# A change to a kernel

A Trainium2 kernel in raw Bass. Each change is traced through the code before it is run; then its result is given, and at the end why.

## The inputs

From the reference program:

~~~python
kernel_name = 'mk_seq_postln_d2_jaxref_r8_988a43'
~~~

The reference program's inputs, by name, type and shape:

~~~text
L0_attn_x: float32 [2, 1024, 256]
L0_attn_w_qkv: float32 [768, 256]
L0_attn_w_out: float32 [256, 256]
L0_attn_b_out: float32 [256]
L0_ffn_w_gate: int8 [256, 1024]
L0_ffn_w_up: int8 [256, 1024]
L0_ffn_w_down: int8 [1024, 256]
L0_ffn_s_gate: float32 [1024]
L0_ffn_s_up: float32 [1024]
L0_ffn_s_down: float32 [256]
L1_attn_wqkv: float32 [768, 256]
L1_attn_wg: float32 [256, 256]
L1_attn_wo: float32 [256, 256]
L1_attn_gn_weight: float32 [4]
L1_attn_gn_bias: float32 [4]
L1_ffn_gate_w: float32 [64, 256]
L1_ffn_experts_w1: float32 [64, 176, 256]
L1_ffn_experts_w2: float32 [64, 256, 176]
L1_ffn_shared_gate_up: float32 [704, 256]
L1_ffn_shared_down: float32 [256, 352]
~~~

## The kernel

This version passes the check below. Parts that the changes do not touch are left out, as marked.

~~~python
from contextlib import ExitStack
import concourse.bass as bass
from concourse import mybir
F32 = mybir.dt.float32
BF16 = mybir.dt.bfloat16
F16 = mybir.dt.float16
I8 = mybir.dt.int8
I32 = mybir.dt.int32
U32 = mybir.dt.uint32
ALU = mybir.AluOpType
ACT = mybir.ActivationFunctionType
AX = mybir.AxisListType
P = 128
BATCH, SEQ, E = 2, 1024, 256
TOK = BATCH * SEQ
KT = E // P
NT = TOK // P
CH = 512
NCH = TOK // CH
EPS = 1e-5
# ... lines 21 to 23 left out
GROUPS = BATCH * H0 // G0
KTS = SEQ // P
QC = SEQ // CH
# ... lines 27 to 31 left out
def scope(nc, ctx, tag):
    made = []
    def sb(name, shape, dt=F32):
        return ctx.enter_context(nc.sbuf_tensor(f"{tag}_{name}", shape, dt))
    def ps(name, shape=(P, CH), dt=F32):
        return ctx.enter_context(nc.psum_tensor(f"{tag}_{name}", list(shape), dt))
    def sem(name):
        made.append(nc.alloc_semaphore(f"{tag}_{name}"))
        return made[-1]
# ... lines 41 to 46 left out
def attend(nc, a, keep):
    with ExitStack() as ctx:
        sb, ps, sem = scope(nc, ctx, "attn")
        x, x_t, ident, ident_bf, o_tok = (keep[n] for n in ("x", "x_t", "ident", "ident_bf", "o_tok"))
        QT = CH // P
        QB = CH // 32
        NB = G0 * QT
        UNITS = GROUPS * QC
        STEPS = UNITS * KTS
# ... lines 56 to 81 left out
        total = [sb("total0", [P, QB]), keep["total"]]
# ... lines 83 to 105 left out
        coef_in, totalled, inverted, sum_chain, summed, combined = (sem(n) for n in (
# ... lines 107 to 130 left out
        def _(sp):
            def save(n):
                c, m = blocks[n]
                qk, half, b, cc = m // 2, m % 2, c // QC, c % QC
# ... lines 135 to 210 left out
        def _(pool):
            done = 0
# ... lines 213 to 280 left out
                pool.tensor_scalar(f["w_up"][:, p, j], f["raw_up"][:, j],
                                   (1.0 / X_SCALE, 1.0 / (X_SCALE * REST_SCALE))[p], None, ALU.mult).then_inc(cast, 1)
# ... lines 283 to 297 left out
        def _(pe):
# ... lines 299 to 322 left out
            def score(n):
# ... lines 324 to 328 left out
                bank = free_slot(slot["score", n])
# ... lines 330 to 334 left out
            def turn_neg(m):
                bank = free_slot(slot["neg", m])
# ... lines 337 to 488 left out
MT = INTER // P
LAG = 1
TC = CH // P
HALVES = 2
# ... lines 493 to 499 left out
def front_views(front):
    small = HALVES * 2 * KT * INTER // 2
    return dict(
        w_up=front[:, 0:small].bitcast(F16).rearrange("p (h j k n) -> p h j k n", h=HALVES, j=2, k=KT),
# ... lines 504 to 509 left out
def norm_parts(makers, keep, turn=True, tag=""):
    sb, ps, sem = makers
    norm = dict(x=keep["x"], x_t=keep["x_t"], ident=keep["ident"], half=keep["neg_half"],
                turn_ps=[ps(f"turn{k}") for k in range(KT)] if turn else None,
                stats=sb(tag + "ln_stats", [P, NT, 6]), mv=sb(tag + "ln_mv", [P, NT, 2]),
                var=sb(tag + "ln_var", [P, NT]), rstd=sb(tag + "ln_rstd", [P, NT]))
    for name in ("summed", "stat", "aggr", "var_in", "rstd_in", "normed", "turned", "kept"):
        norm[name] = sem(name)
    return norm
def norm_add(dve, norm, t, y):
    x = norm["x"]
    return dve.tensor_tensor(x[:, t], y, x[:, t], ALU.add).then_inc(norm["summed"], 1)
def norm_measure(dve, norm, c):
    stats, mv = norm["stats"], norm["mv"]
    for t in range(c * TC, (c + 1) * TC):
        dve.wait_ge(norm["summed"], t + 1)
        dve.bn_stats(stats[:, t], norm["x"][:, t]).then_inc(norm["stat"], 1)
    for t in range(c * TC, (c + 1) * TC):
        dve.wait_ge(norm["stat"], t + 1)
        dve.bn_aggr(mv[:, t], stats[:, t]).then_inc(norm["aggr"], 1)
    dve.wait_ge(norm["aggr"], (c + 1) * TC)
    dve.tensor_scalar(norm["var"][:, c * TC:(c + 1) * TC], mv[:, c * TC:(c + 1) * TC, 1], EPS, None,
                      ALU.add).then_inc(norm["var_in"], 1)
def norm_root(pool, norm, c):
    pool.wait_ge(norm["var_in"], c + 1)
    pool.tensor_tensor(norm["rstd"][:, c * TC:(c + 1) * TC], norm["var"][:, c * TC:(c + 1) * TC],
                       norm["half"][:, 0:TC], ALU.pow).then_inc(norm["rstd_in"], 1)
def norm_scale(dve, norm, c):
    x, mv, rstd = norm["x"], norm["mv"], norm["rstd"]
    dve.wait_ge(norm["rstd_in"], c + 1)
    for t in range(c * TC, (c + 1) * TC):
        dve.tensor_scalar(x[:, t], x[:, t], mv[:, t, 0:1], rstd[:, t:t + 1],
                          ALU.subtract, ALU.mult).then_inc(norm["normed"], 1)
# ... lines 543 to 556 left out
def out_ffn(nc, a, keep):
    with ExitStack() as ctx:
        sb, ps, sem = scope(nc, ctx, "ffn0")
        x_t, o_tok = keep["x_t"], keep["o_tok"]
        f = front_views(keep["front"])
        w_out, w_up, s_up, s_down = (f[n] for n in ("w_out", "w_up", "s_up", "s_down"))
        w_down = sb("w_down", [P, MT, E], BF16)
        prod, pv_t, coef, total = (keep[n] for n in ("prod", "pv_t", "coef", "total"))
        QB = CH // 32
# ... lines 566 to 577 left out
        g_ps = [ps(f"g{i}") for i in range(2)]
        u_ps = [ps(f"u{i}") for i in range(2)]
# ... lines 580 to 582 left out
        gated, upped, silu, fuse, made, scaled = (sem(n) for n in (
            "gated", "upped", "silu", "fuse", "made", "scaled"))
        first = norm_parts((sb, ps, lambda n: sem("first_" + n)), dict(keep), turn=False, tag="first_")
        norm = norm_parts((sb, ps, sem), keep)
# ... lines 587 to 593 left out
        at = {use: n for n, use in enumerate(uses)}
# ... lines 595 to 649 left out
        def _(pe):
# ... lines 651 to 655 left out
            def out(t):
                c = t // TC
                pe.wait_ge(o_turned, KT * (c + 1))
                bank = y_bank("out", t)
# ... lines 660 to 674 left out
            def down(c):
                for t in range(c * TC, (c + 1) * TC):
                    bank = y_bank("down", t)
# ... lines 678 to 710 left out
        def _(act):
            def high(n):
# ... lines 713 to 718 left out
                act.activation(fused[c % 2][0][:, n % MT], stage[n % 3], ACT.Copy).then_inc(high_in, 1)
            def mid(n):
                act.wait_ge(left_in, n + 1)
                act.activation(fused[n // MT % 2][1][:, n % MT], left[n % 2], ACT.Copy).then_inc(mid_in, 1)
            act.activation(w_down[:], f["raw_down"], ACT.Copy).then_inc(cast, 1)
            norm_keep(act, first, 0)
            for c in range(NCH + 2):
                if c < NCH:
                    for m in range(MT):
                        n = c * MT + m
                        act.wait_ge(gated, n + 1)
                        if n >= 2:
                            act.wait_ge(fuse, n - 1)
                        act.activation(gate[n % 2][:], g_ps[n % 2][:], ACT.Silu,
                                       scale=s_up[:, 0, m:m + 1]).then_inc(silu, 1)
# ... lines 734 to 748 left out
        def _(dve):
# ... lines 750 to 761 left out
            def split_piece(c, i):
                k, step = divmod(i, 3)
                parts, chunk = x_parts[c % 2], x_t[:, k, c * CH:(c + 1) * CH]
                done = KT * c + k
                if step == 0:
                    dve.wait_ge(first["kept"], KT * (c + 1))
                    if c >= 2:
                        dve.wait_ge(upped, (c - 1) * MT)
                    dve.tensor_scalar(parts[:, 0, k], chunk, X_SCALE, None, ALU.mult).then_inc(split, 1)
                elif step == 1:
                    dve.wait_ge(split, HALVES * done + 1)
                    dve.scalar_tensor_tensor(out=x_rest[:, k], in0=chunk, scalar=X_SCALE, in1=parts[:, 0, k],
                                             op0=ALU.mult, op1=ALU.subtract).then_inc(halved, 1)
                else:
                    dve.wait_ge(halved, done + 1)
                    dve.tensor_scalar(parts[:, 1, k], x_rest[:, k], REST_SCALE, None, ALU.mult).then_inc(split, 1)
            def close(c):
                for t in range(c * TC, (c + 1) * TC):
                    dve.wait_ge(made, t + 1)
                    if t >= 2:
                        dve.wait_ge(norm["summed"], t - 1)
                    dve.tensor_tensor(y_sb[t % 2][:], y_ps[at["down", t] % 2][:, 0:E], s_down, ALU.mult
                                      ).then_inc(scaled, 1)
                    dve.wait_ge(scaled, t + 1)
                    norm_add(dve, norm, t, y_sb[t % 2][:])
                norm_measure(dve, norm, c)
                norm_scale(dve, norm, c)
# ... lines 789 to 801 left out
            for c in range(NCH + 1):
                if c < NCH:
                    for m in range(MT):
                        n = c * MT + m
                        dve.wait_ge(upped, n + 1)
                        dve.wait_ge(silu, n + 1)
# ... lines 808 to 811 left out
                        dve.scalar_tensor_tensor(out=stage[n % 3], in0=u_ps[n % 2][:],
                                                 scalar=s_up[:, 1, m:m + 1], in1=gate[n % 2][:],
                                                 op0=ALU.mult, op1=ALU.mult).then_inc(fuse, 1)
# ... lines 815 to 833 left out
def retention_tables():
# ... lines 835 to 839 left out
    scale = base[None, :] ** ((t - SEQ // 2) / 512.0)[:, None]
    scale = np.concatenate([scale, scale], axis=-1)
# ... lines 842 to 853 left out
def retention(nc, a, keep):
    with ExitStack() as ctx:
        sb, ps, sem = scope(nc, ctx, "ret")
        x_t, w, tab, gn, loaded = (keep[n] for n in ("x_t", "ret_w", "ret_tab", "gn", "ret_loaded"))
# ... lines 858 to 872 left out
        s_ps = ps("s", (P, 2, CH))
        r_ps = [ps(f"r{i}") for i in range(2)]
        norm = norm_parts((sb, ps, sem), keep, turn=False)
# ... lines 876 to 884 left out
        applied, weighed, made = (sem(n) for n in ("applied", "weighed", "made"))
# ... lines 886 to 915 left out
        def _(pool):
# ... lines 917 to 926 left out
            for n, (c, side, m) in enumerate(rot):
                pool.wait_ge(rot_read, 2 * n + 2)
                pool.wait_ge(sin_done, n + 1)
                pool.tensor_tensor(qk_t[:, side, m, c * CH:(c + 1) * CH], cos_part[:, n % 3], sin_part[:, n % 3],
                                   ALU.add).then_inc(rot_done, 1)
            for b in range(BATCH):
                pool.wait_ge(gvar, b + 1)
                pool.tensor_tensor(gtmp[:, b, 3], gtmp[:, b, 2], norm["half"][:, 0:KT], ALU.pow).then_inc(gpow, 1)
# ... lines 935 to 937 left out
        def _(pe):
# ... lines 939 to 943 left out
            def project(n):
                c, side, m = rot[n]
                bank = free_bank("rot", n)
# ... lines 947 to 950 left out
            def project_v(t):
                bank = free_bank("v", t)
# ... lines 953 to 956 left out
            def turn_k(t):
                bank = free_bank("k", t)
# ... lines 959 to 962 left out
            def states(b):
                for n in range(STATES):
                    t = b * KTS + n
                    if n % 4 == 0:
                        bank = free_bank("state", 2 * b + n // 4)
# ... lines 968 to 975 left out
            def gate(n):
                c, m = gates[n]
                bank = free_bank("gate", n)
# ... lines 979 to 1010 left out
            def out(t):
                pe.wait_ge(weighed, KT * (t // TC + 1))
                if t >= 2:
                    pe.wait_ge(norm["summed"], t - 1)
# ... lines 1015 to 1059 left out
        def _(act):
            def apply(b):
                act.wait_ge(gcoef, b + 1)
                for c in range(b * QC, (b + 1) * QC):
                    for m in range(KT):
                        at = ret[:, m, c * CH:(c + 1) * CH]
                        act.activation(at, at, ACT.Identity, scale=gtmp[:, b, 4, m:m + 1],
                                       bias=gtmp[:, b, 5, m:m + 1]).then_inc(applied, 1)
            for b in range(BATCH):
                first = b * KTS
                for t in range(first, first + KTS):
                    act.wait_ge(v_made, t + 1)
                    act.activation(v[:, t], a_ps[slot["v", t] % len(a_ps)][:, 0:E], ACT.Copy).then_inc(v_in, 1)
# ... lines 1073 to 1078 left out
                for n in range(b * QC * KT, (b + 1) * QC * KT):
                    c, m = gates[n]
                    act.wait_ge(g_made, n + 1)
                    act.activation(mish[:, m, c * CH:(c + 1) * CH], a_ps[slot["gate", n] % len(a_ps)][:],
                                   ACT.Copy).then_inc(g_done, 1)
                if b:
                    apply(b - 1)
                for t in range(first, first + KTS):
                    act.wait_ge(ret_made, t + 1)
                    act.activation(ret[:, :, t * P:(t + 1) * P], r_ps[t % 2][:, 0:KT * P].rearrange(
                        "p (m t) -> p m t", m=KT), ACT.Copy).then_inc(ret_in, 1)
                    if t % KTS < 3 * QC:
                        step, cc = (t % KTS) // QC, t % QC
                        c = b * QC + cc
                        at = soft[:, :, cc * CH:(cc + 1) * CH]
                        act.wait_ge((g_low, g_exp, g_ln)[step], c + 1)
                        if step == 0:
                            act.activation(at, at, ACT.Exp).then_inc(g_exp, 1)
                        elif step == 1:
                            act.activation(at, at, ACT.Ln, bias=1.0).then_inc(g_ln, 1)
                        else:
                            act.activation(at, at, ACT.Tanh).then_inc(g_tanh, 1)
# ... lines 1101 to 1104 left out
        def _(dve):
            swap = [i ^ 1 for i in range(32)]
            def rotate(n):
                c, side, m = rot[n]
                cc = c % QC
                bank = a_ps[slot["rot", n] % len(a_ps)]
# ... lines 1111 to 1113 left out
                dve.stream_shuffle(sin_part[:, n % 3], bank[:], swap).then_inc(rot_read, 1)
                dve.tensor_tensor(cos_part[:, n % 3], bank[:],
                                  tab[:, side, 0, m, cc * CH:(cc + 1) * CH], ALU.mult).then_inc(rot_read, 1)
                dve.wait_ge(rot_read, 2 * n + 2)
                dve.tensor_tensor(sin_part[:, n % 3], sin_part[:, n % 3],
                                  tab[:, side, 1, m, cc * CH:(cc + 1) * CH], ALU.mult).then_inc(sin_done, 1)
            def sum_states(b):
                for n in range(STATES):
# ... lines 1122 to 1124 left out
                    bank = a_ps[slot["state", 2 * b + n // 4] % len(a_ps)]
                    for r in (0, D1):
                        got = bank[r:r + D1, n % 4 * P:(n % 4 + 1) * P].rearrange("p (m d) -> p m d", m=KT)
# ... lines 1128 to 1133 left out
            def mask(t):
# ... lines 1135 to 1137 left out
                dve.tensor_tensor(masked[t % 2][:], s_ps[:, :, 0:KT * P].rearrange("p i (m t) -> p i m t", m=KT),
                                  causal[:].unsqueeze(1).to_broadcast([P, 2, KT, P]), ALU.mult).then_inc(mask_done, 1)
            def moments(b):
                dve.wait_ge(ret_in, KTS * (b + 1))
                for m in range(KT):
                    for c in range(QC):
                        at = b * SEQ + c * CH
                        dve.bn_stats(gstat[:, m, c], ret[:, m, at:at + CH]).then_inc(gstats, 1)
                dve.wait_ge(gstats, KT * QC * (b + 1))
                for m in range(KT):
                    dve.bn_aggr(gmv[:, b, m], gstat[:, m].rearrange("p a b -> p (a b)")).then_inc(gchain, 1)
                dve.wait_ge(gchain, 8 * b + 2)
                dve.tensor_tensor(gtmp[:, b, 0], gmv[:, b, :, 0], gmv[:, b, :, 0], ALU.mult).then_inc(gchain, 1)
                dve.wait_ge(gchain, 8 * b + 3)
                dve.tensor_tensor(gmv[:, b, :, 1], gmv[:, b, :, 1], gtmp[:, b, 0], ALU.add).then_inc(gmoment, 1)
            def coefficients(b):
                g = gtmp[:, b]
                dve.wait_ge(ggroup, b + 1)
                got = s_ps[:, 0, 0:2 * KT].rearrange("p (a b) -> p a b", b=2)
                dve.tensor_copy(g[:, 1], got[:, :, 0]).then_inc(gchain, 1)
                dve.wait_ge(gchain, 8 * b + 4)
                dve.tensor_tensor(g[:, 0], g[:, 1], g[:, 1], ALU.mult).then_inc(gchain, 1)
                dve.wait_ge(gchain, 8 * b + 5)
                dve.tensor_tensor(g[:, 2], got[:, :, 1], g[:, 0], ALU.subtract).then_inc(gchain, 1)
                dve.wait_ge(gchain, 8 * b + 6)
                dve.tensor_scalar(g[:, 2], g[:, 2], 0.0, EPS, ALU.max, ALU.add).then_inc(gvar, 1)
                dve.wait_ge(gpow, b + 1)
                dve.tensor_tensor(g[:, 4], g[:, 3], gn[:, 0], ALU.mult).then_inc(gchain, 1)
                dve.wait_ge(gchain, 8 * b + 7)
                dve.tensor_tensor(g[:, 0], g[:, 1], g[:, 4], ALU.mult).then_inc(gchain, 1)
                dve.wait_ge(gchain, 8 * b + 8)
                dve.tensor_tensor(g[:, 5], gn[:, 1], g[:, 0], ALU.subtract).then_inc(gcoef, 1)
# ... lines 1170 to 1175 left out
            def close_mish(c):
                dve.wait_ge(g_tanh, c + 1)
                at = mish[:, :, c * CH:(c + 1) * CH]
                dve.tensor_tensor(at, at, soft[:, :, c % QC * CH:(c % QC + 1) * CH], ALU.mult).then_inc(mish_done, 1)
            def weigh(n):
# ... lines 1181 to 1183 left out
                at = ret[:, m, c * CH:(c + 1) * CH]
                dve.tensor_tensor(at, at, mish[:, m, c * CH:(c + 1) * CH], ALU.mult).then_inc(weighed, 1)
# ... lines 1186 to 1188 left out
            def add(c):
# ... lines 1190 to 1195 left out
            for b in range(BATCH):
# ... lines 1197 to 1209 left out
                if b:
                    add_tile(TC - 1)
                    norm_measure(dve, norm, 0)
# ... lines 1213 to 1216 left out
            norm_scale(dve, norm, 0)
            add(1)
            for n in range(QC * KT, 2 * QC * KT):
                weigh(n)
            norm_measure(dve, norm, 1)
            norm_scale(dve, norm, 1)
            for c in range(2, NCH):
                add(c)
                norm_measure(dve, norm, c)
                norm_scale(dve, norm, c)
EXPERTS, TOP, WIDE = 64, 6, 176
HALF = WIDE // 2
# ... lines 1229 to 1238 stand in the diff
    with ExitStack() as ctx:
        sb, ps, sem = scope(nc, ctx, "route")
        x, x_t = keep["x"], keep["x_t"]
        weight, dst_i, tok_i, mask, owner, ident = (keep[n] for n in (
            "weight", "dst_i", "tok_i", "mask", "owner", "ident"))
        slot_i = sb("slot_i", [P, NT, TOP], I32)
# ... lines 1245 to 1249 left out
        expo = sb("expo", [P, NT, TOP])
# ... lines 1251 to 1255 left out
        k_rows = sb("k_rows", [P, TOP - 1])
        zeros = sb("zeros", [P, (TOP - 1) * FULL], F16)
# ... lines 1258 to 1260 left out
        sums = sb("sums", [P, NT + 1, EXPERTS], BF16)
        before = sb("before", [P, P], BF16)
# ... lines 1263 to 1270 left out
        slot = sb("slot", [P, NT, TOP])
        low_i, high_i = sb("low_i", [P, NT, TOP], I32), sb("high_i", [P, NT, TOP], I32)
        low, high = sb("low", [P, NT, TOP]), sb("high", [P, NT, TOP])
        HOTS = 16
        hot_low = sb("hot_low", [P, HOTS, P], F16)
        hot_high = sb("hot_high", [P, HOTS, FULL], F16)
        first_k = sb("first_k", [P, FULL])
        tok_f = sb("tok_f", [P, FULL])
        k_at = sb("k_at", [P, TOP, FULL])
        k_sum = sb("k_sum", [P, FULL])
        size = sb("size", [P, EXPERTS])
        passed = sb("passed", [P, 2, 2, EXPERTS - 1])
        bound = sb("bound", [P, 2, 2])
        spread = sb("spread", [TILES // 2, 4, TILES // 2])
        above = sb("above", [P, TILES])
        turns = sb("turns", [P, 2])
# ... lines 1287 to 1292 stand in the diff
        b_ps = ps("b")
        w_r_in, x_out = sem("w_r_in"), sem("x_out")
        consts, lg_made, lg_in, best_in, bi_in, vc = (sem(n) for n in (
            "consts", "lg_made", "lg_in", "best_in", "bi_in", "vc"))
        exp_in, placed, counted, based, owned, owner_out, owner_in = (sem(n) for n in (
            "exp_in", "placed", "counted", "based", "owned", "owner_out", "owner_in"))
        split, hot_low_in, hot_in, hot_used = (sem(n) for n in ("split", "hot_low_in", "hot_in", "hot_used"))
        spread_in, bounded, tok_in = sem("spread_in"), sem("bounded"), sem("tok_in")
        PER_BANK = CH // EXPERTS
        pairs = [(t, k) for t in range(NT) for k in range(TOP)]
        A_VC = 8 + TOP - 1 + NT
        block = ctx.enter_context(nc.Block())
# ... lines 1305 to 1310 stand in the diff
            sp.wait_ge(owner_out, 16)
            sp.dma_start(owner[:], a["owners"].rearrange("(o n) -> o n", o=1)).then_inc(owner_in, 16)
            sp.wait_ge(owner_in, 16)
            sp.wait_ge(x_out, 16)
        @block.gpsimd
        def _(pool):
            done = 0
            def ordered(instruction):
                nonlocal done
                instruction.then_inc(consts, 1)
                done += 1
                pool.wait_ge(consts, done)
# ... lines 1323 to 1333 left out
            ordered(pool.iota(k_rows[:], pattern=[[TOK, TOP - 1]], base=0, channel_multiplier=0,
                              allow_small_or_imprecise_dtypes=True))
            ordered(pool.memset(before[:], 1.0))
            ordered(pool.memset(below[:], 1.0))
            ordered(pool.affine_select(out=before[:], in_=before[:], compare_op=ALU.is_gt, fill=0.0,
                                       base=0, pattern=[[1, P]], channel_multiplier=-1))
            ordered(pool.affine_select(out=below[:, 0], in_=below[:, 0], compare_op=ALU.is_gt, fill=0.0,
                                       base=0, pattern=[[1, EXPERTS]], channel_multiplier=-1))
# ... lines 1342 to 1347 stand in the diff
                    pool.wait_ge(hot_used, n - HOTS + 1)
                pool.tensor_scalar(hot_low[:, n % HOTS], iota[:, 0:P], low[:, t, k:k + 1], None,
# ... lines 1350 to 1361 stand in the diff
            for t in range(NT):
                out = l_ps[t // PER_BANK][:, t % PER_BANK * EXPERTS:(t % PER_BANK + 1) * EXPERTS]
                pe.matmul(out, before[:], member[:, t], start=True, stop=False)
                mm = pe.matmul(out, ones[:], sums[:, t], start=False, stop=True)
            mm.then_inc(placed, 1)
            pe.matmul(m_ps[0:EXPERTS, 0:1], sums[:, NT], ones[:, 0:1], start=True, stop=True).then_inc(counted, 1)
# ... lines 1368 to 1384 stand in the diff
                act.wait_ge(lg_made, PER_BANK * (i + 1))
                act.activation(logit[:, i * PER_BANK:(i + 1) * PER_BANK], l_ps[i][:].rearrange(
# ... lines 1387 to 1392 stand in the diff
            def chain(instruction):
                nonlocal steps
                instruction.then_inc(vc, 1)
                steps += 1
                dve.wait_ge(vc, steps)
# ... lines 1398 to 1407 left out
            chain(dve.tensor_tensor(expo[:], best[:, :, 0:TOP], best[:, :, 0:1].to_broadcast([P, NT, TOP]),
                                    ALU.subtract))
# ... lines 1410 to 1446 left out
            dve.tensor_tensor(spread[:], ident[0:TILES // 2, 0:TILES // 2].unsqueeze(1)
                              .to_broadcast([TILES // 2, 4, TILES // 2]),
                              bound[0:TILES // 2].rearrange("p a i -> p (a i)").unsqueeze(2)
                              .to_broadcast([TILES // 2, 4, TILES // 2]), ALU.mult).then_inc(spread_in, 1)
# ... lines 1451 to 1464 left out
            for n, (t, k) in enumerate(pairs):
                if n >= HOTS:
                    dve.wait_ge(hot_used, n - HOTS + 1)
                if n % 2 == 0:
                    dve.tensor_scalar(hot_low[:, n % HOTS], iota[:, 0:P], low[:, t, k:k + 1], None, ALU.is_equal)
                dve.tensor_scalar(hot_high[:, n % HOTS], iota[:, 0:FULL], high[:, t, k:k + 1], token[:, t:t + 1],
                                  ALU.is_equal, ALU.mult).then_inc(hot_in, 1)
# ... lines 1472 to 1474 left out
            dve.scalar_tensor_tensor(out=mask[:].rearrange("p (q i) -> p q i", i=2), in0=high_end, scalar=lane[:, 0:1],
                                     in1=above[:].rearrange("p (q i) -> p q i", i=2), op0=ALU.is_gt, op1=ALU.mult)
            dve.wait_ge(hot_used, len(pairs))
            most = m_ps[:, 0:(TOP - 1) * FULL].rearrange("p (k j) -> p k j", k=TOP - 1)
            last = t_ps[:, 2 * P:2 * P + FULL]
            chain(dve.tensor_reduce(first_k[:], most.rearrange("p k j -> p j k"), AX.X, ALU.add))
            chain(dve.scalar_tensor_tensor(out=tok_f[:], in0=first_k[:], scalar=-1.0, in1=last, op0=ALU.add, op1=ALU.add))
            dve.tensor_copy(tok_i[:], tok_f[:]).then_inc(tok_in, 1)
            chain(dve.scalar_tensor_tensor(out=k_at[:, 0:TOP - 1], in0=most, scalar=0.0,
                                           in1=k_rows[:].unsqueeze(2).to_broadcast([P, TOP - 1, FULL]),
                                           op0=ALU.is_gt, op1=ALU.mult))
            chain(dve.tensor_scalar(k_at[:, TOP - 1], last, 0.0, float((TOP - 1) * TOK), ALU.is_gt, ALU.mult))
            chain(dve.tensor_reduce(k_sum[:], k_at[:].rearrange("p k j -> p j k"), AX.X, ALU.add))
            chain(dve.tensor_tensor(dst_i[:], k_sum[:], tok_f[:], ALU.add))
            dve.wait_ge(tok_in, 1)
def experts(nc, a, keep):
    with ExitStack() as ctx:
# ... lines 1492 to 1526 stand in the diff
        padded = sem("padded")
        turned, tile_in, xt_in, h_made, h_in, y_made, y_in = (sem(n) for n in (
            "turned", "tile_in", "xt_in", "h_made", "h_in", "y_made", "y_in"))
        block = ctx.enter_context(nc.Block())
        @block.sync
        def _(sp):
            sp.wait_ge(padded, 2 + B)
            for b in range(STEPS):
                n = b % B
                e = sp.value_load(owner[0:1, b:b + 1], min_val=0, max_val=EXPERTS - 1)
                if b >= B:
# ... lines 1538 to 1563 stand in the diff
                if t >= RB:
                    pool.wait_ge(turned, t - RB + 1)
                pool.indirect_dma_start(rows[t % RB], None, a["x_rows"], bass.IndirectOffsetOnAxis(
                    ap=tok_i[:, t:t + 1], axis=0)).then_inc(rows_in[t % RB], 16)
            def scatter(t):
                pool.wait_ge(y_in, t + EXPERTS)
                pool.indirect_dma_start(a["y_rows"], bass.IndirectOffsetOnAxis(ap=dst_i[:, t:t + 1], axis=0),
                                        sums[:, t % RING], None).then_inc(y_out[t % YB], 16)
            for t in range(LEAD):
                gather(t)
            for b in range(STEPS):
                if b + LEAD < FULL:
                    gather(b + LEAD)
                if b >= EXPERTS:
                    scatter(b - EXPERTS)
            scatter(FULL - 1)
            for n in range(RB):
# ... lines 1581 to 1588 stand in the diff
            def turn(t):
                pe.wait_ge(rows_in[t % RB], 16 * (t // RB + 1))
                if t >= 2:
                    pe.wait_ge(tile_in, t - 1)
                for k in range(KT):
                    mm = pe.transpose(xt_ps[t % 2][:, k * P:(k + 1) * P], rows[t % RB][:, k * P:(k + 1) * P], ident[:])
                mm.then_inc(turned, 1)
            def up(b):
                n = b % B
                pe.wait_ge(w_in[n], 32 * (b // B + 1))
                pe.wait_ge(xt_in, b + 1)
                if b >= 2:
                    pe.wait_ge(h_in, b - 1)
                for j in range(2):
                    for k in range(KT):
                        mm = pe.matmul(h_ps[b % 2][0:HALF, j * P:(j + 1) * P], w1[n][:, k, j], xt[b % XB][:, 0, k],
                                       start=(k == 0), stop=(k == KT - 1))
                mm.then_inc(h_made, 1)
            def down(b):
                pe.wait_ge(h_in, b + 1)
                if b >= 2:
                    pe.wait_ge(y_in, b - 1)
                for j in range(2):
                    mm = pe.matmul(y_ps[b % 2][:, 0:E], ht[b % 2][:, j], w2[b % B][:, j], start=(j == 0), stop=(j == 1))
                mm.then_inc(y_made, 1)
            turn(0)
            turn(1)
            for b in range(STEPS):
                if b + 2 < FULL:
                    turn(b + 2)
                up(b)
# ... lines 1620 to 1653 stand in the diff
                act.wait_ge(turned, t + 1)
                if t >= RING:
                    act.wait_ge(xt_in, t - RING + EXPERTS)
                act.activation(tiles[:, t % RING], xt_ps[t % 2][:, 0:KT * P].rearrange("p (k t) -> p k t", k=KT),
                               ACT.Copy).then_inc(tile_in, 1)
            def take_tile(b):
                at = act.value_load(owner[0:1, 2 * P + b:2 * P + b + 1], min_val=0, max_val=RING - 1)
                act.wait_ge(tile_in, min(b + 1, FULL))
                if b >= XB:
                    act.wait_ge(h_made, b - XB + 1)
                act.activation(xt[b % XB][:], tiles[:, bass.ds(at, 1)], ACT.Copy).then_inc(xt_in, 1)
            def silu_tile(b):
# ... lines 1666 to 1668 left out
                act.activation(ht[b % 2][0:HALF], h_ps[b % 2][0:HALF, 0:2 * P].rearrange(
                    "p (j t) -> p j t", j=2), ACT.Silu).then_inc(h_in, 1)
            act.wait_ge(padded, 2 + B)
            keep_tile(0)
            take_tile(0)
            keep_tile(1)
            for b in range(STEPS):
                if b + 1 < STEPS:
                    take_tile(b + 1)
# ... lines 1678 to 1690 stand in the diff
                dve.memset(m[:], 0.0).then_inc(padded, 1)
            def clear(t):
                if t >= RING:
                    dve.wait_ge(y_out[(t - RING) % YB], 16 * ((t - RING) // YB + 1))
                dve.memset(sums[:, t % RING], 0.0).then_inc(cleared, 1)
            clear(0)
            clear(1)
            for b in range(STEPS):
                at = dve.value_load(owner[0:1, 2 * P + b:2 * P + b + 1], min_val=0, max_val=RING - 1)
                if b + 2 < FULL:
                    clear(b + 2)
                dve.wait_ge(cleared, min(b + 1, FULL))
                dve.wait_ge(y_made, b + 1)
                if b >= 1:
                    dve.wait_ge(y_in, b)
# ... lines 1706 to 1745 stand in the diff
        keep = dict(keep, weight=sb("weight", [P, NT, TOP]), dst_i=sb("dst_i", [P, FULL], I32), mask=sb("mask", [P, TILES]),
                    tok_i=sb("tok_i", [P, FULL], I32), owner=sb("owner", [1, 4 * P], I32))
        route(nc, a, keep)
        experts(nc, a, keep)
def program(nc, a, out, stages=9):
    with ExitStack() as ctx:
        sb, ps, sem = scope(nc, ctx, "keep")
        keep = dict(x=sb("x", [P, NT, E]), x_t=sb("x_t", [P, KT, TOK]), ident=sb("ident", [P, P]),
                    ident_bf=sb("ident_bf", [P, P], BF16), neg_half=sb("neg_half", [P, NT]))
        if stages >= 0:
            with ExitStack() as own:
# ... lines 1757 to 1762 left out
                with ExitStack() as first:
                    sb2 = scope(nc, first, "l0b")[0]
                    keep.update(front=sb2("front", [P, FRONT]), prod=sb2("prod", [P, KTS, CH // 32, D0]),
                                pv_t=sb2("pv_t", [P, KTS, CH // 32, 2 * D0]), coef=sb2("coef", [P, CH // 32, KTS]),
                                total=sb2("total", [P, CH // 32]))
# ... lines 1768 to 1776 left out
def store(nc, a, keep, out):
    with ExitStack() as ctx:
        sb, ps, sem = scope(nc, ctx, "store")
        stored = sem("stored")
        block = ctx.enter_context(nc.Block())
        @block.sync
        def _(sp):
            for c in range(NCH):
                sp.dma_start(out.rearrange("(t p) n -> p t n", p=P)[:, c * TC:(c + 1) * TC],
                             keep["x"][:, c * TC:(c + 1) * TC]).then_inc(stored, 16)
            sp.wait_ge(stored, 16 * NCH)
# ... lines 1788 to 1830 left out
def scratch(nc, a):
# ... lines 1832 to 1835 left out
    a["y_rows"] = nc.dram_tensor("y_rows", (Y_ROWS, E), F32, kind="Internal").ap()
~~~

## The check

Each version is built for the chip and then run in the instruction-level simulator with its race detector on. The run must end, and the outputs must be finite and agree with the reference within bounds. A version can fail by a data race, a semaphore race, a deadlock, NaN or inf, wrong values, a read of memory that it has not written, or a refusal by the build. The simulator fills memory that was never written with NaN and refuses most reads of bytes that still belong to an earlier tile. The race detector takes semaphore waits and drains, with what follows from them, as order. Queue order serves between TensorE's matmuls and transposes, except in the row-tile case below; on another engine it does not order a compute instruction's write after an earlier compute instruction's read, whatever the distance. It also counts as data races, when nothing orders them, two engines on one PSUM bank and 32-partition quadrant, reads included; two matmuls from different row tiles of one tiling mode into one bank and quadrant; and two Pool instructions in which different Q7 cores both read or both write the same 16 partitions, the cores being counted from each operand's start partition. A wait on an engine's compute instruction covers its earlier compute instructions. Most reads of SBUF or PSUM bytes last written under another tensor's name are refused, padding included.

## Change 1, to the kernel above

~~~diff
--- before.py
+++ after.py
@@ -1229,10 +1229,13 @@
 HPAD = 96
 SHARED = 2 * WIDE
 SH_TILES = (128, 128, 96)
+ST = len(SH_TILES)
 FULL = TOK * TOP // P
 STEPS = FULL + EXPERTS - 1
 TILES = STEPS + 1
 RING = 70
+TAKEN = range(TOP - 4, TOP)
+NORM = ((0, 4), (4, 8), (8, 12), (12, 15), (15, 16))
 Y_ROWS = TOP * TOK
 assert sum(SH_TILES) == SHARED
 def route(nc, a, keep):
@@ -1287,6 +1290,15 @@
         past = sb("past", [P, 2, EXPERTS - 1])
         owner_f, owner_i = sb("owner_f", [P, 2, 2]), sb("owner_i", [P, 2, 2], I32)
         tile_f = sb("tile_f", [P, 2])
+        w_up = sb("w_up", [P, KT, 2 * SHARED])
+        w_down = sb("w_down", [P, ST, E])
+        sh_gate = [sb(f"sh_gate{i}", [P, CH]) for i in range(2)]
+        sh_up = [sb(f"sh_up{i}", [P, CH]) for i in range(2)]
+        sh_h = [sb(f"sh_h{i}", [P, ST, CH]) for i in range(NCH)]
+        g_ps, u_ps, s_ps = ps("g"), ps("u"), ps("s")
+        sh_in, gated, upped, silu, u_in, fuse, sh_made, sh_kept = (sem(n) for n in (
+            "sh_in", "gated", "upped", "silu", "u_in", "fuse", "sh_made", "sh_kept"))
+        UNITS = NCH * ST
         l_ps = [ps(f"l{i}") for i in range(2)]
         m_ps = ps("m")
         t_ps = ps("t")
@@ -1305,6 +1317,9 @@
         @block.sync
         def _(sp):
             sp.dma_start(w_r[:], a["w_router"].rearrange("(k p) n -> p k n", p=P)).then_inc(w_r_in, 16)
+            sp.dma_start(w_up[:], a["w_sh_up"].rearrange("(k p) n -> p k n", p=P)).then_inc(sh_in, 16)
+            for m, width in enumerate(SH_TILES):
+                sp.dma_start(w_down[0:width, m], a["w_sh_down"][m * P:m * P + width]).then_inc(sh_in, 16)
             sp.dma_start(a["x_rows"].rearrange("(t p) n -> p t n", p=P), x[:]).then_inc(x_out, 16)
             sp.wait_ge(owned, 1)
             sp.dma_start(a["owners"].rearrange("(j p a) -> p j a", p=P, j=2), owner_i[:]).then_inc(owner_out, 16)
@@ -1342,6 +1357,12 @@
             ordered(pool.affine_select(out=below[:, 1], in_=below[:, 1], compare_op=ALU.is_ge, fill=0.0,
                                        base=0, pattern=[[1, EXPERTS]], channel_multiplier=-1))
             ordered(pool.memset(sums[:, 0], 0.0))
+            for n in range(UNITS):
+                width = SH_TILES[n % ST]
+                pool.wait_ge(silu, n + 1)
+                pool.wait_ge(u_in, n + 1)
+                pool.tensor_tensor(sh_h[n // ST][0:width, n % ST], sh_gate[n % 2][0:width], sh_up[n % 2][0:width],
+                                   ALU.mult).then_inc(fuse, 1)
             pool.wait_ge(split, 1)
             for n, (t, k) in list(enumerate(pairs))[1::2]:
                 if n >= HOTS:
@@ -1350,12 +1371,35 @@
                                    ALU.is_equal).then_inc(hot_low_in, 1)
         @block.tensor
         def _(pe):
+            def shared_up(n):
+                width, at = SH_TILES[n % ST], slice(n // ST * CH, (n // ST + 1) * CH)
+                for j, (bank, free, done) in enumerate(((g_ps, silu, gated), (u_ps, u_in, upped))):
+                    if n:
+                        pe.wait_ge(free, n)
+                    for k in range(KT):
+                        col = j * SHARED + n % ST * P
+                        mm = pe.matmul(bank[0:width, :], w_up[:, k, col:col + width], x_t[:, k, at],
+                                       start=(k == 0), stop=(k == KT - 1))
+                    mm.then_inc(done, 1)
+            def shared_down(t):
+                if t >= 2:
+                    pe.wait_ge(sh_kept, t - 1)
+                pe.wait_ge(fuse, (t // TC + 1) * ST)
+                out = s_ps[:, t % 2 * E:(t % 2 + 1) * E]
+                pe.matmul(out, ident[:], x[:, t], start=True, stop=False)
+                for m, width in enumerate(SH_TILES):
+                    mm = pe.matmul(out, sh_h[t // TC][0:width, m, t % TC * P:(t % TC + 1) * P], w_down[0:width, m],
+                                   start=False, stop=(m == ST - 1))
+                mm.then_inc(sh_made, 1)
             pe.wait_ge(w_r_in, 16)
             for t in range(NT):
                 for k in range(KT):
                     mm = pe.matmul(l_ps[t // PER_BANK][:, t % PER_BANK * EXPERTS:(t % PER_BANK + 1) * EXPERTS],
                                    x_t[:, k, t * P:(t + 1) * P], w_r[:, k], start=(k == 0), stop=(k == KT - 1))
                 mm.then_inc(lg_made, 1)
+            pe.wait_ge(sh_in, 16 * (1 + ST))
+            for n in range(5):
+                shared_up(n)
             pe.wait_ge(consts, 14)
             pe.wait_ge(vc, A_VC)
             pe.wait_ge(lg_in, 2)
@@ -1368,17 +1412,27 @@
             pe.wait_ge(vc, A_VC + 1)
             pe.matmul(t_ps[:, 0:2 * EXPERTS], count[:], below[:].rearrange("p a e -> p (a e)"),
                       start=True, stop=True).then_inc(based, 1)
+            shared_up(5)
+            shared_up(6)
             pe.matmul(m_ps[:, 0:(TOP - 1) * FULL], zeros[:, 0:P], zeros[:], start=True, stop=False)
             pe.wait_ge(spread_in, 1)
             pe.matmul(b_ps[:, 0:2 * TILES], ones_f[:], spread[:].rearrange("p a q -> p (a q)"),
                       start=True, stop=True).then_inc(bounded, 1)
+            for n in range(7, UNITS):
+                shared_up(n)
+            for n in range(3):
+                shared_down(n)
             for n, (t, k) in enumerate(pairs):
+                if n >= HOTS and n % 8 == 0:
+                    shared_down(n // 8 + 1)
                 pe.wait_ge(hot_in, n + 1)
                 if n % 2:
                     pe.wait_ge(hot_low_in, n // 2 + 1)
                 place_in = m_ps[:, k * FULL:(k + 1) * FULL] if k < TOP - 1 else t_ps[:, 2 * P:2 * P + FULL]
                 pe.matmul(place_in, hot_low[:, n % HOTS], hot_high[:, n % HOTS],
                           start=(t == 0 and k == TOP - 1), stop=(t == NT - 1 and k >= TOP - 2)).then_inc(hot_used, 1)
+            for t in range(len(pairs) // 8 + 1, NT):
+                shared_down(t)
         @block.scalar
         def _(act):
             for i in range(2):
@@ -1387,6 +1441,18 @@
                     "p (t e) -> p t e", e=EXPERTS), ACT.Copy).then_inc(lg_in, 1)
             act.wait_ge(vc, 3)
             act.activation(expo[:], expo[:], ACT.Exp).then_inc(exp_in, 1)
+            for n in range(UNITS):
+                width = SH_TILES[n % ST]
+                act.wait_ge(gated, n + 1)
+                if n >= 2:
+                    act.wait_ge(fuse, n - 1)
+                act.activation(sh_gate[n % 2][0:width], g_ps[0:width, :], ACT.Silu).then_inc(silu, 1)
+                act.wait_ge(upped, n + 1)
+                act.activation(sh_up[n % 2][0:width], u_ps[0:width, :], ACT.Copy).then_inc(u_in, 1)
+            act.wait_ge(x_out, 16)
+            for t in range(NT):
+                act.wait_ge(sh_made, t + 1)
+                act.activation(x[:, t], s_ps[:, t % 2 * E:(t % 2 + 1) * E], ACT.Copy).then_inc(sh_kept, 1)
         @block.vector
         def _(dve):
             steps = 0
@@ -1492,35 +1558,33 @@
         sb, ps, sem = scope(nc, ctx, "exp")
         tok_i, dst_i, mask, owner, ident = (keep[n] for n in ("tok_i", "dst_i", "mask", "owner", "ident"))
         x, x_t, weight = keep["x"], keep["x_t"], keep["weight"]
-        B, RB, YB, XB, LEAD, GB = 5, 9, 8, 2, 6, 8
-        ST = len(SH_TILES)
+        B, RB, YB, XB, LEAD = 5, 9, 8, 2, 6
         w1 = [sb(f"w1_{i}", [P, KT, 2, HALF]) for i in range(B)]
         w2 = [sb(f"w2_{i}", [HPAD, 2, E]) for i in range(B)]
         rows_all = sb("rows", [P, RB * E])
         rows = [rows_all[:, i * E:(i + 1) * E] for i in range(RB)]
-        w_up = rows_all[:, 0:2 * KT * SHARED].rearrange("p (k n) -> p k n", k=KT)
-        w_down = rows_all[:, 2 * KT * SHARED:2 * KT * SHARED + ST * E].rearrange("p (m n) -> p m n", m=ST)
         tiles = sb("tiles", [P, RING, KT, P])
-        flat = tiles[:].rearrange("p r k n -> p (r k n)")
-        EARLY = FULL - RING
-        sh_gate = [flat[:, EARLY * E + i * CH:EARLY * E + (i + 1) * CH] for i in range(2)]
-        sh_h = [flat[:, EARLY * E + (2 + i * ST) * CH:EARLY * E + (2 + (i + 1) * ST) * CH].rearrange(
-            "p (m n) -> p m n", m=ST) for i in range(2)]
-        GOT = EARLY * E + (2 + 2 * ST) * CH
-        got = [flat[:, at:at + TOP * E].rearrange("p (k n) -> p k n", k=TOP) for at in
-               [GOT + i * TOP * E for i in range(GB // 2)] + [i * TOP * E for i in range(GB // 2)]]
         xt = [sb(f"xt{i}", [P, 1, KT, P]) for i in range(XB)]
         ht = [sb(f"ht{i}", [HPAD, 2, P]) for i in range(2)]
         sums = sb("sums", [P, RING, E])
+        LOW = RING // TOP
+        flat = tiles[:].rearrange("p r k n -> p (r k n)")
+        got = [(flat[:, t * TOP * E:(t + 1) * TOP * E] if t < LOW else
+                sums[:].rearrange("p r n -> p (r n)")[:, (t - LOW) * TOP * E:(t - LOW + 1) * TOP * E]
+                ).rearrange("p (k n) -> p k n", k=TOP) for t in range(NT)]
+        over = sums[:].rearrange("p r n -> p (r n)")[:, (NT - LOW) * TOP * E:]
+        EARLY = RB * E // P // len(TAKEN) * len(TAKEN)
+        diag = [rows_all[:, i * P:(i + 1) * P] for i in range(EARLY)] + [
+            over[:, i * P:(i + 1) * P] for i in range(len(TAKEN) * NT - EARLY)]
         cleared = sem("cleared")
         xt_ps = [ps(f"xt_ps{i}") for i in range(2)]
         h_ps = [ps(f"h_ps{i}") for i in range(2)]
         y_ps = [ps(f"y_ps{i}") for i in range(2)]
-        g_ps, u_ps, s_ps = xt_ps, h_ps, [ps(f"s_ps{i}") for i in range(2)]
+        s_ps = [ps(f"s_ps{i}") for i in range(2)]
+        diag_in, weighed = sem("diag_in"), sem("weighed")
         norm = norm_parts((sb, ps, lambda n: sem("ln_" + n)), keep, turn=False)
-        sh_in, added, stored = sem("sh_in"), sem("added"), sem("stored")
-        got_in = [sem(f"got_in{i}") for i in range(GB)]
-        gated, upped, silu, fuse, sh_made = (sem(n) for n in ("gated", "upped", "silu", "fuse", "sh_made"))
+        added, stored = sem("added"), sem("stored")
+        got_in = [sem(f"got_in{t}") for t in range(NT)]
         w_in = [sem(f"w_in{i}") for i in range(B)]
         rows_in = [sem(f"rows_in{i}") for i in range(RB)]
         y_out = [sem(f"y_out{i}") for i in range(YB)]
@@ -1538,26 +1602,17 @@
                     sp.wait_ge(y_made, b - B + 1)
                 sp.dma_start(w1[n][:], a["w1"][e].rearrange("p (k j n) -> p k j n", k=KT, j=2)).then_inc(w_in[n], 16)
                 sp.dma_start(w2[n][0:HALF], a["w2"][e].rearrange("p (j n) -> p j n", j=2)).then_inc(w_in[n], 16)
-                if b == FULL + 2 * B:
-                    sp.wait_ge(turned, FULL)
-                    sp.dma_start(w_up, a["w_sh_up"].rearrange("(k p) n -> p k n", p=P)).then_inc(sh_in, 16)
-                    for m, width in enumerate(SH_TILES):
-                        sp.dma_start(w_down[0:width, m], a["w_sh_down"][m * P:m * P + width]).then_inc(sh_in, 16)
             for n in range(B):
                 sp.wait_ge(w_in[n], 32 * len(range(n, STEPS, B)))
             sp.wait_ge(xt_in, STEPS)
             for n in range(YB):
                 sp.wait_ge(y_out[n], 16 * len(range(n, FULL, YB)))
             for t in range(NT):
-                if t >= GB:
-                    sp.wait_ge(added, (t - GB + 1) * TOP)
-                sp.dma_start(got[t % GB], a["y_rows"].rearrange("(k t p) n -> t p k n", k=TOP, p=P)[t]
-                             ).then_inc(got_in[t % GB], 16)
-            for c in range(NCH):
-                sp.wait_ge(norm["normed"], (c + 1) * TC)
-                sp.dma_start(a["out"].rearrange("(t p) n -> p t n", p=P)[:, c * TC:(c + 1) * TC],
-                             x[:, c * TC:(c + 1) * TC]).then_inc(stored, 16)
-            sp.wait_ge(stored, 16 * NCH)
+                sp.dma_start(got[t], a["y_rows"].rearrange("(k t p) n -> t p k n", k=TOP, p=P)[t]).then_inc(got_in[t], 16)
+            for a0, a1 in NORM:
+                sp.wait_ge(norm["normed"], a1)
+                sp.dma_start(a["out"].rearrange("(t p) n -> p t n", p=P)[:, a0:a1], x[:, a0:a1]).then_inc(stored, 16)
+            sp.wait_ge(stored, 16 * len(NORM))
         @block.gpsimd
         def _(pool):
             def gather(t):
@@ -1581,8 +1636,10 @@
                 pool.wait_ge(rows_in[n], 16 * len(range(n, FULL, RB)))
             for n in range(YB):
                 pool.wait_ge(y_out[n], 16 * len(range(n, FULL, YB)))
-            for c in range(NCH):
-                norm_root(pool, norm, c)
+            for n, (a0, a1) in enumerate(NORM):
+                pool.wait_ge(norm["var_in"], n + 1)
+                pool.tensor_tensor(norm["rstd"][:, a0:a1], norm["var"][:, a0:a1], norm["half"][:, a0:a1],
+                                   ALU.pow).then_inc(norm["rstd_in"], 1)
         @block.tensor
         def _(pe):
             pe.wait_ge(padded, 2 + B)
@@ -1620,34 +1677,15 @@
                 if b >= 1:
                     down(b - 1)
             down(STEPS - 1)
-            def shared_up(c):
-                for m, width in enumerate(SH_TILES):
-                    n = c * ST + m
-                    for j, (bank, free, done) in enumerate(((g_ps, silu, gated), (u_ps, fuse, upped))):
-                        if n >= 2:
-                            pe.wait_ge(free, n - 1)
-                        for k in range(KT):
-                            col = j * SHARED + m * P
-                            mm = pe.matmul(bank[n % 2][0:width, :], w_up[:, k, col:col + width],
-                                           x_t[:, k, c * CH:(c + 1) * CH], start=(k == 0), stop=(k == KT - 1))
-                        mm.then_inc(done, 1)
-            def shared_down(c):
-                for t in range(c * TC, (c + 1) * TC):
-                    if t >= 2:
-                        pe.wait_ge(norm["summed"], t - 1)
-                    for m, width in enumerate(SH_TILES):
-                        pe.wait_ge(fuse, c * ST + m + 1)
-                        mm = pe.matmul(s_ps[t % 2][:, 0:E], sh_h[c % 2][0:width, m, t % TC * P:(t % TC + 1) * P],
-                                       w_down[0:width, m], start=(m == 0), stop=(m == ST - 1))
-                    mm.then_inc(sh_made, 1)
-            pe.wait_ge(sh_in, 16 * (1 + ST))
-            pe.wait_ge(tile_in, FULL)
-            pe.wait_ge(h_in, STEPS)
-            shared_up(0)
-            for c in range(1, NCH):
-                shared_up(c)
-                shared_down(c - 1)
-            shared_down(NCH - 1)
+            for t in range(NT):
+                if t >= 4:
+                    pe.wait_ge(norm["summed"], t - 3)
+                pe.wait_ge(got_in[t], 16)
+                for i, k in enumerate(TAKEN):
+                    pe.wait_ge(diag_in, t * len(TAKEN) + i + 1)
+                    mm = pe.matmul(s_ps[t // 2 % 2][:, t % 2 * E:(t % 2 + 1) * E], diag[t * len(TAKEN) + i], got[t][:, k],
+                                   start=(i == 0), stop=(k == TOP - 1))
+                mm.then_inc(weighed, 1)
         @block.scalar
         def _(act):
             def keep_tile(t):
@@ -1678,13 +1716,13 @@
                 if b + 2 < FULL:
                     keep_tile(b + 2)
                 silu_tile(b)
-            act.wait_ge(xt_in, STEPS)
-            for n in range(NCH * ST):
-                width = SH_TILES[n % ST]
-                act.wait_ge(gated, n + 1)
-                if n >= 2:
-                    act.wait_ge(fuse, n - 1)
-                act.activation(sh_gate[n % 2][0:width], g_ps[n % 2][0:width, :], ACT.Silu).then_inc(silu, 1)
+            act.wait_ge(turned, FULL)
+            for n in range(len(TAKEN) * NT):
+                if n == EARLY:
+                    for m in range(YB):
+                        act.wait_ge(y_out[m], 16 * len(range(m, FULL, YB)))
+                t, k = n // len(TAKEN), TAKEN[n % len(TAKEN)]
+                act.activation(diag[n], ident[:], ACT.Copy, scale=weight[:, t, k:k + 1]).then_inc(diag_in, 1)
         @block.vector
         def _(dve):
             for m in ht + w2:
@@ -1706,40 +1744,36 @@
                 dve.scalar_tensor_tensor(out=sums[:, bass.ds(at, 1)], in0=y_ps[b % 2][:, 0:E].unsqueeze(1),
                                          scalar=mask[:, b:b + 1], in1=sums[:, bass.ds(at, 1)],
                                          op0=ALU.mult, op1=ALU.add).then_inc(y_in, 1)
-            def fuse_shared(c, m):
-                n, width = c * ST + m, SH_TILES[m]
-                dve.wait_ge(upped, n + 1)
-                dve.wait_ge(silu, n + 1)
-                if c >= 2:
-                    dve.wait_ge(sh_made, (c - 1) * TC)
-                dve.tensor_tensor(sh_h[c % 2][0:width, m], u_ps[n % 2][0:width, :], sh_gate[n % 2][0:width],
-                                  ALU.mult).then_inc(fuse, 1)
-            def gather_sum(t):
-                for k in range(TOP):
-                    n = t * TOP + k
-                    dve.wait_ge(got_in[t % GB], 16 * (t // GB + 1))
+            def total(t):
+                dve.wait_ge(got_in[t], 16)
+                for k in range(TOP - 4):
                     if k:
-                        dve.wait_ge(added, n)
-                    dve.scalar_tensor_tensor(x[:, t], got[t % GB][:, k], weight[:, t, k:k + 1], x[:, t],
-                                             ALU.mult, ALU.add).then_inc(added, 1)
-            def close(c):
-                for t in range(c * TC, (c + 1) * TC):
-                    dve.wait_ge(added, (t + 1) * TOP)
-                    dve.wait_ge(sh_made, t + 1)
-                    norm_add(dve, norm, t, s_ps[t % 2][:, 0:E])
-                norm_measure(dve, norm, c)
-            dve.wait_ge(xt_in, STEPS)
-            for m in range(ST):
-                fuse_shared(0, m)
-            for c in range(NCH):
-                for m in range(TC):
-                    if m < ST and c + 1 < NCH:
-                        fuse_shared(c + 1, m)
-                    gather_sum(c * TC + m)
-                close(c)
-                if c >= 1:
-                    norm_scale(dve, norm, c - 1)
-            norm_scale(dve, norm, NCH - 1)
+                        dve.wait_ge(added, t * 2 + k)
+                    op = dve.scalar_tensor_tensor(x[:, t], got[t][:, k], weight[:, t, k:k + 1], x[:, t], ALU.mult, ALU.add)
+                    op.then_inc(added, 1)
+                dve.wait_ge(added, (t + 1) * (TOP - 4))
+                dve.wait_ge(weighed, t + 1)
+                norm_add(dve, norm, t, s_ps[t // 2 % 2][:, t % 2 * E:(t % 2 + 1) * E])
+            def measure(t):
+                dve.wait_ge(norm["summed"], t + 1)
+                dve.bn_stats(norm["stats"][:, t], x[:, t]).then_inc(norm["stat"], 1)
+                dve.wait_ge(norm["stat"], t + 1)
+                dve.bn_aggr(norm["mv"][:, t], norm["stats"][:, t]).then_inc(norm["aggr"], 1)
+            def scale(n):
+                dve.wait_ge(norm["rstd_in"], n + 1)
+                for t in range(*NORM[n]):
+                    dve.tensor_scalar(x[:, t], x[:, t], norm["mv"][:, t, 0:1], norm["rstd"][:, t:t + 1],
+                                      ALU.subtract, ALU.mult).then_inc(norm["normed"], 1)
+            for n, (a0, a1) in enumerate(NORM):
+                for t in range(a0, a1):
+                    total(t)
+                    measure(t)
+                dve.wait_ge(norm["aggr"], a1)
+                dve.tensor_scalar(norm["var"][:, a0:a1], norm["mv"][:, a0:a1, 1], EPS, None,
+                                  ALU.add).then_inc(norm["var_in"], 1)
+                if n:
+                    scale(n - 1)
+            scale(len(NORM) - 1)
 def moe(nc, a, keep):
     with ExitStack() as ctx:
         sb, ps, sem = scope(nc, ctx, "moe")
~~~

### Trace

1. The hunks, in order.
- Constants: `ST`, `TAKEN = range(2, 6)` and the five ranges in `NORM` are new.
- route allocations: `w_up`, `w_down`, two `sh_gate`, two `sh_up`, four `sh_h`; PSUM `g`, `u`, `s`; eight semaphores.
- route sync: four loads on `sh_in`.
- route Pool: twelve products into `sh_h`.
- route PE: `shared_up`, `shared_down`, spread around the old matmuls.
- route ACT: Silu and Copy out of `g_ps` and `u_ps`, then copies of `s_ps` into `x`.
- experts allocations: `got` and `diag` become views of `tiles`, `sums` and `rows_all`; `s_ps` keeps two banks, now holding two tiles each.
- experts sync: the shared loads go, sixteen `got_in`, stores by `NORM`.
- experts Pool: the root by `NORM`.
- experts PE: weighted sums through `diag`.
- experts ACT: writes `diag`.
- experts DVE: two of six terms, the norm per tile.

2. Space. route adds 5632 + 3072 + 4096 + 4096 + 24576 = 41472 bytes per partition. Its other tensors are partly unseen, so a total cannot be formed. The PSUM of route is `g`, `u`, `s`, `l0`, `l1`, `m`, `t`, `b`: eight banks of 2 KiB, which just fits. experts adds no SBUF tensor; its banks are xt, h, y and s twice each, again eight.

3. Does `shared_up` reuse its banks safely? For n = 0 there is no wait. For n = 1, `pe.wait_ge(free, n)` requires silu 1 on `g_ps` and u_in 1 on `u_ps`, which are the increments of the ACT reads of n = 0. For n = 11 it requires 11. ACT reads only after `gated` or `upped` n + 1. One bank per operand, writer and reader alternate; ordered.

4. Staging: at n = 2 ACT overwrites `sh_gate[0]` after `fuse` 1, and the Pool product of n = 0 is finished then. `sh_up[0]` follows on the same ACT queue after that wait. Pool reads 128 or 96 partitions that ACT wrote in the same width. GpSimd touches only SBUF here, so rule 3 of the PSUM page is kept.

5. Can the new waits cycle in route? PE needs silu before `shared_up(1)`; ACT gets there after `vc` 3, which DVE reaches from the logits ACT copied earlier. Pool's products need only ACT. Its `hot_low` work follows them, and PE runs all twelve `shared_up` before the pairs loop. The deciding DVE lines before `spread_in` are partly left out; the printed ones show no wait on Pool's later work. Tile numbering: `range(3)` gives 0 to 2, n = 16, 24, ..., 88 gives 3 to 12, the tail gives 13 to 15. No gap.

6. `s_ps` in route. It is `ps("s")`, with the default shape (P, CH) in fp32: 512 columns, 2 KiB, one bank. Tile t goes to `s_ps[:, t % 2 * E:(t % 2 + 1) * E]`, so tile 0 is columns 0 to 255 and tile 1 is columns 256 to 511 of that same bank. The only guards are:
`if t >= 2: pe.wait_ge(sh_kept, t - 1)` and `pe.wait_ge(fuse, (t // TC + 1) * ST)`.
ACT does `act.wait_ge(sh_made, t + 1)` and then reads its half.
By hand: tile 0 waits `fuse` 3, issues its matmuls, and the last increments sh_made to 1. Tile 1 has no `sh_kept` wait; `fuse` 3 is already reached. So PE starts `ident` times `x[:, 1]` into columns 256 to 511 while ACT, released by sh_made 1, reads columns 0 to 255. Does anything order that ACT read against the matmuls of tile 1? ACT's earlier wait `x_out` only delays the read, and PE waits on nothing ACT does after it. At t = 2, `sh_kept` 1 orders the copy of tile 0 but not that of tile 1. At t = 5, `sh_kept` 4 covers tiles 0 to 3, leaving the copy of tile 4 open beside the write of tile 5.

7. Do disjoint columns excuse it? The Trainium skill's page "PSUM — Partial Sum Buffer" says collisions are by bank and 32-partition quadrant, whether the engines touch the same bytes or disjoint columns, and that colliding readers get wrong data. All 128 partitions are used on both sides, so all four quadrants are shared. The check names such a pair a data race. This one is unordered in the first two tiles.

8. Accumulation in that bank: tile 1's start clears bits of the bank, but tile 0's group of four matmuls has ended by then in PE order. The values themselves would be right.

9. `x` in route: ACT overwrites `x[:, t]` after `x_out` 16 and after `sh_made`, which covers PE's own read of `x[:, t]`. Closed.

10. `got` and `diag`. LOW is 70 // 6 = 11; `got` 0 to 10 takes 16896 of 17920 elements of `tiles`, and 11 to 15 takes 7680 of `sums`. `over` has 10240 left; EARLY is 18 // 4 * 4 = 16, so 48 blocks need 6144. They fit. sync waits `xt_in` STEPS and all `y_out`; the last scatter waited `y_in` 95 + 64 = 159. ACT waits `turned` FULL before `rows_all` and all `y_out` before `over`. Ordered.

11. `s_ps` in experts. `s_ps[t // 2 % 2]` puts tiles 0 and 1 in one bank. PE waits `summed` t - 3 only from t = 4. After `weighed` 1, DVE's `norm_add` for tile 0 reads columns 0 to 255 of bank 0; PE goes on to tile 1 in the same bank after `got_in[1]` and `diag_in`, neither of which follows from DVE. At t = 5, `summed` 2 covers tiles 0 and 1, and tile 4's read in the same bank is open beside tile 5's write. The same fault a second time, PE against DVE.

12. The norm: at n = 1 the `aggr` wait is 8 and `var_in` goes to 2, matching Pool's n + 1; the last is 16 and 5. The `added` counts, two per tile, match their waits. These close.

13. Weighing: space and legality show no refusal, the waits show no cycle, and every new name is written before it is read. The fault met first is PE writing one half of the route bank `s` while ACT reads the other, with no wait in either direction between tile 0's copy and tile 1's matmuls. It needs no particular timing, since the detector goes by order. The forecast is a data race on that PSUM bank, with the experts bank as the second instance.

Verdict before the run: it fails with a data race (chance of passing: 4 in 100).

### Result

The version failed with a data race.

~~~text
PsumBankConflict: PSUM bank conflict (core 0): Activation READ(route_s) and the earlier PE WRITE(route_s) both use PSUM bank 2, partitions 0-31, and nothing orders them: the earlier instruction is PE instruction #2914 and engine Activation is only synchronized with PE instructions through #2910.
Prior Instruction I-9722 :  PE Matmult out=[dt.float32@route_s_set+256:[[512, 128], [1, 256]]] in=[dt.float32@route_w_down_set+512:[[768, 96], [1, 256]], dt.float32@route_sh_h0_set+1152:[[1536, 96], [1, 128]]] start_tensor_calc=False stop_tensor_calc=True tile_size=(128, 128) tile_position=(0, 0)  update:S[route_sh_made]++1
Current Instruction I-10115 : ACT Activation wait:S[route_sh_made]>=1 out=[dt.float32@keep_x_set:[[4096, 128], [1, 256]]] in=[dt.float32@route_s_set:[[512, 128], [1, 256]], 0, 1, 0] func=ActivationFunctionType.Copy  update:S[route_sh_kept]++1
~~~

## Trying a fix

Steps 6 and 7 found this fault: PE #2914 writes `route_s_set+256`, tile 1, while ACT reads columns 0 to 255 after `sh_made` 1, known only through #2910. Step 11 gives the twin in experts. Each bank needs its previous reader waited for: `sh_kept` t in route, alternating banks in experts.

~~~diff
--- before.py
+++ after.py
@@ -1383,6 +1383,6 @@
                     mm.then_inc(done, 1)
             def shared_down(t):
-                if t >= 2:
-                    pe.wait_ge(sh_kept, t - 1)
+                if t:
+                    pe.wait_ge(sh_kept, t)
                 pe.wait_ge(fuse, (t // TC + 1) * ST)
                 out = s_ps[:, t % 2 * E:(t % 2 + 1) * E]
@@ -1679,10 +1679,10 @@
             down(STEPS - 1)
             for t in range(NT):
-                if t >= 4:
-                    pe.wait_ge(norm["summed"], t - 3)
+                if t >= 2:
+                    pe.wait_ge(norm["summed"], t - 1)
                 pe.wait_ge(got_in[t], 16)
                 for i, k in enumerate(TAKEN):
                     pe.wait_ge(diag_in, t * len(TAKEN) + i + 1)
-                    mm = pe.matmul(s_ps[t // 2 % 2][:, t % 2 * E:(t % 2 + 1) * E], diag[t * len(TAKEN) + i], got[t][:, k],
+                    mm = pe.matmul(s_ps[t % 2][:, 0:E], diag[t * len(TAKEN) + i], got[t][:, k],
                                    start=(i == 0), stop=(k == TOP - 1))
                 mm.then_inc(weighed, 1)
@@ -1754,5 +1754,5 @@
                 dve.wait_ge(added, (t + 1) * (TOP - 4))
                 dve.wait_ge(weighed, t + 1)
-                norm_add(dve, norm, t, s_ps[t // 2 % 2][:, t % 2 * E:(t % 2 + 1) * E])
+                norm_add(dve, norm, t, s_ps[t % 2][:, 0:E])
             def measure(t):
                 dve.wait_ge(norm["summed"], t + 1)
~~~

In route, tile t now starts only after ACT has copied tile t - 1, which needs just `x_out` and the earlier `sh_made`, so no cycle forms. In experts, tile t reuses the bank of tile t - 2 after `summed` t - 1, while the other bank is read. No space is added. The remaining risk is a later fault that the first stop hid, likely in left-out lines; the printed waits on `got`, `diag` and `x` appear to close. Chance of passing: 88 in 100.

The patched version passed the check.

The pass confirms that the patched version has no unordered pair left on these banks; it was not run on a chip. The patch cures the fault. It gives up, in route, PE working on one tile while ACT copies the previous one, and in experts two of the four tiles in flight. "needs just `x_out` and the earlier `sh_made`" is too narrow: ACT's copies also follow its `gated`, `upped` and `fuse` waits. The experts hunks were not tested alone.

## Why change 1 failed

The deciding rule, in the message and on the Trainium skill's page on PSUM, goes by bank and 32-partition quadrant. Before the change route had no bank `s`, and experts gave each tile of a pair its own bank, with `summed` at t - 1.

On hardware the fault could also give an error and wrong values (not run): that page measures TensorE writes against ScalarE reads as `PSUM_COLLISION`, status 1004, with mostly wrong data for the reader.

The trace in hindsight. The forecast of the trace was right. Step 6 decided it, and step 7 supplied the bank rule. Step 8's "The values themselves would be right" holds for the accumulation bits only: under a collision the PSUM page gives the reader mostly wrong data, as step 7 itself says. Among the figures that hold are 41472 bytes, `sh_kept` 4 at t = 5, and 95 + 64 = 159.

Step 5 rested partly on left-out DVE lines. Step 11's second fault, DVE against PE in experts, was never reported by a run of its own, since the first run stopped in route. It follows from the code, and the patched version lacks it: `s_ps[t % 2][:, 0:E]`, with `summed` at t - 1 from t = 2.

To carry over. When a change packs two tiles into halves of one PSUM bank, check that the reader of one half is ordered against the matmuls of the other half, since the rule goes by bank and quadrant and not by columns.
